# A change to a kernel

A Trainium2 kernel in raw Bass. Each change is traced through the code before it is run; then its result is given, and at the end why.

## The kernel

This version passes the check below. Parts that the changes do not touch are left out, as marked.

~~~python
import concourse.bass as bass
from concourse import mybir
from contextlib import ExitStack
FIELDS = 26
EMB = 32
HC = 128
P = 128
QUADS = P // EMB
SLOTS = 2
RING = 4
HALF = FIELDS // 2
B1, B2 = 7, HALF - 7
VARS = FIELDS + 1
ONE = HALF
VW0 = HALF + 1
LOOK0, LOOKS = 21, 2
CUTS = 3
DENSE_CUTS = ((0, 0), (0, 1), (0, 2), None, (1, 0), (1, 1), (2, 0), (2, 1))
def tri(n):
    return n * (n + 1) // 2
def tri_row(n, a):
    return a * n - a * (a - 1) // 2
U_T1 = 0
U_T2 = U_T1 + tri(B1)
U_11 = U_T2 + tri(B2)
U_X = U_11 + 1
U_1U = U_X + B1 * B2
U_ROWS = U_1U + HALF
W_T1 = 0
W_T2 = W_T1 + tri(B1)
W_X = W_T2 + tri(B2)
W_ROWS = W_X + B1 * B2
COL_W = U_ROWS
COL_X = COL_W + W_ROWS
COLS = COL_X + HALF * HALF
U_TO_U = 22
U_TO_W = U_X - U_TO_U
W_TO_W = P - W_ROWS - U_TO_W
W_TO_P = W_X - W_TO_W
P_PER = P // W_TO_P
P_TILES = -(-HALF // P_PER)
X_PER = P // HALF
X_TILES = -(-HALF // X_PER)
FIRST_U, FIRST_W, FIRST_P, FIRST_X, M_TILES = 0, 1 + HALF, 2 + 2 * HALF, 2 + 2 * HALF + P_TILES, \
    2 + 2 * HALF + P_TILES + X_TILES
def m_rows(m):
    if m < FIRST_W:
        return U_ROWS + (U_TO_U if m > FIRST_U else 0)
    if m < FIRST_P:
        return P if m < FIRST_P - 1 else W_ROWS
    if m < FIRST_X:
        return W_TO_P * min(P_PER, HALF - P_PER * (m - FIRST_P))
    return HALF * min(X_PER, HALF - X_PER * (m - FIRST_X))
PER_BANK = 512 // (VARS * QUADS)
BANKS = EMB // PER_BANK
FILLS = 2 * BANKS
def dlrm_tower(nc, dense_t, ids, look_ids, look_tables, tables, w_top1, b_top1, w_top2, b_top2, w_top3, w1, b1, w2, b2, y):
    fp32 = mybir.dt.float32
    fp32r = mybir.dt.float32r
    bf16 = mybir.dt.bfloat16
    i32 = mybir.dt.int32
    ALU = mybir.AluOpType
    ACT = mybir.ActivationFunctionType
    batch = dense_t.shape[1]
    n_dense = dense_t.shape[0]
    tiles = batch // P
    rows = P
    m1 = w_top1.shape[1] // P
    m2 = w_top2.shape[1] // P
    look_per = -(-look_tables.shape[1] // P)
    look_parts = look_tables.shape[1] // look_per
    assert FILLS % RING == 0 and tiles % SLOTS == 0 and 2 * HC + n_dense == w_top1.shape[0]
    assert look_per * look_parts == look_tables.shape[1] and HALF <= LOOK0 <= FIELDS - LOOKS
    assert COLS <= 512 and m1 * rows <= 512 and m2 * P <= 512 and n_dense * len(DENSE_CUTS) == P
    ctx = ExitStack()
    with ctx:
        def sb(name, shape, dt=fp32):
            return ctx.enter_context(nc.sbuf_tensor(name, shape, dt))
        def ps(name, shape):
            return ctx.enter_context(nc.psum_tensor(name, shape, fp32))
        def sem(name):
            return ctx.enter_context(nc.semaphore(name))
        ids_all = sb("ids_all", [P, tiles, FIELDS], i32)
        idx = [sb(f"idx{s}", [P, FIELDS], i32) for s in range(SLOTS)]
        gath = [sb(f"gath{s}", [P, FIELDS, EMB]) for s in range(SLOTS)]
        look_ids_sb = sb("look_ids_sb", [P, LOOKS, rows], i32)
        look_rows = sb("look_rows", [P, look_per], i32)
        look_rest = sb("look_rest", [P, LOOKS, look_per, EMB])
        look_cuts = sb("look_cuts", [P, LOOKS, look_per, CUTS, EMB], bf16)
        hits = sb("hits", [P, LOOKS, look_per, rows], bf16)
        emb_t = [sb(f"emb_t{s}", [P, EMB, VARS]) for s in range(SLOTS)]
        diag = [sb(f"diag{s}", [P, EMB, VARS, QUADS]) for s in range(SLOTS)]
        v_space = sb("v_space", [P, FIELDS * COLS])
        v = v_space[:, :].rearrange("p (j c) -> p j c", c=COLS)
        prod = [[sb("prod_u0", [P, EMB, U_ROWS])[:, :, :], sb("prod_w0", [P, EMB, W_ROWS])[:, :, :]],
                [sb("prod_u1", [P, EMB, U_ROWS])[:, :, :],
                 v_space[:, 0:EMB * W_ROWS].rearrange("p (c x) -> p c x", x=W_ROWS)]]
        mom = sb("mom", [P, M_TILES, rows])
        inner = [sb("inner_u", [U_X, HALF, rows]), sb("inner_w", [W_X, HALF, rows])]
        fold_w = sb("fold_w", [P, M_TILES, HC])
        w1_sb = sb("w1_sb", [P, FIELDS, FIELDS])
        w1_pairs = sb("w1_pairs", [P, COLS])
        w2_sb = fold_w[:, 0:FIELDS, :]
        b2_sb = sb("b2_sb", [P, 1])
# ... lines 105 to 118 left out
        h2_sb = sb("h2_sb", [P, m2 * P])
        y_sb = sb("y_sb", [P, tiles])
        spare = mom[:, :, :].rearrange("p m b -> p (m b)")
        dense_in = spare[:, 0:batch]
        wt2_in = spare[:, batch:batch + m1 * m2 * P].rearrange("p (k m) -> p k m", k=m1)
        wt1_dense_in = spare[0:n_dense, batch + m1 * m2 * P:batch + m1 * (m2 + 1) * P]
        wt1_dense_cuts = inner[1][0:n_dense, :, :].rearrange("p j b -> p (j b)").bitcast(bf16)[
            :, 0:CUTS * m1 * P].rearrange("p (c m) -> p c m", c=CUTS)
        bank = [ps(f"bank{i}", [P, 512]) for i in range(RING)]
        z_ps = ps("z_ps", [P, 2, rows])
        h1_ps = ps("h1_ps", [P, m1, rows])
        h2_ps = ps("h2_ps", [P, m2 * P])
        look_ps = ps("look_ps", [P, LOOKS, CUTS, EMB])
        ids_loaded = sem("ids_loaded")
        w1_loaded = sem("w1_loaded")
        w2_loaded = sem("w2_loaded")
        mlp_loaded = sem("mlp_loaded")
        cut_loaded = sem("cut_loaded")
        look_table_loaded = sem("look_table_loaded")
        look_ids_loaded = sem("look_ids_loaded")
        consts_set = sem("consts_set")
        ident_zeroed = sem("ident_zeroed")
        ident_set = sem("ident_set")
        w1_diag_set = sem("w1_diag_set")
        w1_summed = sem("w1_summed")
        v_filled = sem("v_filled")
        v_copied = sem("v_copied")
# ... lines 146 to 150 left out
        look_rows_set = sem("look_rows_set")
        cut_made = sem("cut_made")
        rest_made = sem("rest_made")
        dense_cut = sem("dense_cut")
        dense_rest = sem("dense_rest")
        wt1_dense_cut = sem("wt1_dense_cut")
        wt1_dense_rest = sem("wt1_dense_rest")
        wt1_dense_zeroed = sem("wt1_dense_zeroed")
        wt1_dense_moved = sem("wt1_dense_moved")
        wt2_cut = sem("wt2_cut")
# ... lines 161 to 164 left out
        hits_ready = sem("hits_ready")
        looked_up = sem("looked_up")
        look_copied = sem("look_copied")
# ... lines 168 to 184 left out
        y_weighed = sem("y_weighed")
        y_ready = sem("y_ready")
        y_stored = sem("y_stored")
        W1_LOADS, MLP_LOADS, CUT_LOADS = 2, 4, 2 + len(DENSE_CUTS)
        CONSTS = 3 * SLOTS
        PARTS = 2
        joined_u = v[:, HALF:, COL_X:COL_X + U_ROWS + U_TO_U]
        joined_w = v[:, 0:HALF, COL_X:COL_X + P]
# ... lines 193 to 204 left out
        TRIANGLES = ((U_T1, B1, 0), (U_T2, B2, B1), (COL_W + W_T1, B1, HALF), (COL_W + W_T2, B2, HALF + B1))
        block = ctx.enter_context(nc.Block())
        @block.sync
        def _(sp):
            sp.dma_start(ids_all[:, :, :], ids).then_inc(ids_loaded, 16)
            sp.dma_start(w1_sb[:, :, :], w1).then_inc(w1_loaded, 16)
            sp.dma_start(w1_pairs[:, U_11:U_11 + 1], b1).then_inc(w1_loaded, 16)
            sp.dma_start(w2_sb[:, :, :], w2).then_inc(w2_loaded, 16)
            sp.dma_start(b2_sb[:, :], b2).then_inc(w2_loaded, 16)
            sp.dma_start(look_rest[0:look_parts, :, :, :],
                         look_tables.rearrange("f (p i) k -> p f i k", i=look_per)).then_inc(look_table_loaded, 16)
            def load_look_ids(t):
                sp.dma_start(look_ids_sb[:, :, :],
                             look_ids[bass.ds(t, 1), :, :].broadcast_to([P, LOOKS, rows])).then_inc(
                                 look_ids_loaded, 16)
            load_look_ids(0)
            sp.dma_start(wt1[:, :, :], w_top1[0:2 * HC, :].rearrange("(k p) m -> p k m", p=P)).then_inc(mlp_loaded, 16)
            for slot in range(len(DENSE_CUTS)):
                sp.dma_start(dense_in[slot * n_dense:(slot + 1) * n_dense, :], dense_t).then_inc(cut_loaded, 16)
            sp.dma_start(wt1_dense_in, w_top1[2 * HC:2 * HC + n_dense, :]).then_inc(cut_loaded, 16)
            sp.dma_start(wt2_in, w_top2.rearrange("(k p) m -> p k m", p=P)).then_inc(cut_loaded, 16)
            sp.dma_start(wt3[:, :], w_top3.broadcast_to([P, m2 * P])).then_inc(mlp_loaded, 16)
            sp.dma_start(bt1[:, :], b_top1).then_inc(mlp_loaded, 16)
            sp.dma_start(bt2[:, :], b_top2.broadcast_to([P, m2 * P])).then_inc(mlp_loaded, 16)
            def move(tile, lane, src, signal):
                sp.dma_start(mom[lane:lane + src.shape[0], tile, :], src).then_inc(signal, 16)
            def move_u(t):
                sp.wait_ge(bank_emptied, PARTS * (FILLS * t + BANKS))
                move(slice(FIRST_U + 1, FIRST_W), U_ROWS, inner[0][0:U_TO_U, :, :], u_moved)
                move(slice(FIRST_W, FIRST_P - 1), W_ROWS, inner[0][U_TO_U:U_X, :, :], w_moved)
                for k in range(X_PER):
                    n = len(range(k, HALF, X_PER))
                    move(slice(FIRST_X, FIRST_X + n), k * HALF,
                         mom[U_1U:U_ROWS, FIRST_U + 1 + k:FIRST_W:X_PER, :], x_moved)
            def move_w(t):
                sp.wait_ge(bank_emptied, PARTS * FILLS * (t + 1))
                move(slice(FIRST_W, FIRST_P - 1), W_ROWS + U_TO_W, inner[1][0:W_TO_W, :, :], w_moved)
                for k in range(P_PER):
                    n = len(range(k, HALF, P_PER))
                    move(slice(FIRST_P, FIRST_P + n), k * W_TO_P, inner[1][W_TO_W:W_X, k::P_PER, :], p_moved)
            def next_look_ids(t):
                sp.wait_ge(hits_ready, t)
                load_look_ids(t)
            def tile(t):
                if not (isinstance(t, int) and t + 2 >= tiles):
                    next_look_ids(t + 2)
                move_u(t)
                move_w(t)
            next_look_ids(1)
            sp.wait_ge(wt1_dense_cut, CUTS)
            sp.wait_ge(wt1_dense_zeroed, 1)
            for slot, parts in enumerate(DENSE_CUTS):
                if parts is not None:
                    sp.dma_start(wt1_dense[slot * n_dense:(slot + 1) * n_dense, :],
                                 wt1_dense_cuts[:, parts[1], :]).then_inc(wt1_dense_moved, 16)
            next_look_ids(2)
            move_u(0)
# ... lines 262 to 265 left out
            tile(tiles - 1)
            sp.wait_ge(y_ready, tiles)
            sp.dma_start(y, y_sb[:, :]).then_inc(y_stored, 16)
            sp.wait_ge(y_stored, 16)
        @block.gpsimd
        def _(pool):
            def gather(t, s, free):
                if free is not None:
                    pool.wait_ge(transposed, free)
                nc.gpsimd.tensor_copy(idx[s][:, :], ids_all[:, t, :]).then_inc(idx_staged, 1)
                pool.wait_ge(idx_staged, t + 1)
                pool.sem_inc(tile_begun, 1)
                for f in range(HALF):
                    nc.gpsimd.indirect_dma_start(
                        gath[s][:, f, :], None, tables[f],
                        bass.IndirectOffsetOnAxis(idx[s][:, f:f + 1], 0)).then_inc(gathered_u[s], 16)
                for f in [*range(HALF, LOOK0), *range(LOOK0 + LOOKS, FIELDS)]:
                    nc.gpsimd.indirect_dma_start(
                        gath[s][:, f, :], None, tables[f],
                        bass.IndirectOffsetOnAxis(idx[s][:, f:f + 1], 0)).then_inc(gathered_w[s], 16)
            nc.gpsimd.iota(look_rows[:, :], pattern=[[1, look_per]], base=0,
                           channel_multiplier=look_per).then_inc(look_rows_set, 1)
            nc.gpsimd.memset(ident[:, :], 0.0).then_inc(ident_zeroed, 1)
            pool.wait_ge(ident_zeroed, 1)
            nc.gpsimd.affine_select(out=ident[:, :], in_=ident[:, :], compare_op=ALU.not_equal, fill=1.0, base=0,
                                    pattern=[[-1, P]], channel_multiplier=1).then_inc(ident_set, 1)
            pool.wait_ge(ids_loaded, 16)
            for s in range(SLOTS):
                gather(s, s, None)
            with pool.Fori(1, tiles // SLOTS) as n:
                for s in range(SLOTS):
                    gather(SLOTS * n + s, s, 2 * (SLOTS * (n - 1) + s + 1))
        @block.scalar
        def _(act):
            act.wait_ge(w1_loaded, 16 * W1_LOADS)
            for first, size, field in TRIANGLES:
                for a in range(size):
                    col = first + tri_row(size, a)
                    last = nc.scalar.copy(w1_pairs[:, col:col + 1], w1_sb[:, field + a, field + a:field + a + 1])
            last.then_inc(w1_diag_set, 1)
            act.wait_ge(w2_loaded, 32)
            nc.scalar.mul(b2_k[:, :], b2_sb[:, :], float(EMB)).then_inc(b2_scaled, 1)
            for j in range(FIELDS):
                act.wait_ge(v_filled, j + 1)
                nc.scalar.copy(v[:, j, :], bank[j % RING][:, 0:COLS]).then_inc(v_copied, 1)
            def copy_fold_w():
                for k, (size, at, sources) in enumerate(lots):
                    act.wait_ge(wt_filled, k + 1)
                    nc.scalar.copy(fold_w[0:size, at:at + len(sources), :],
                                   bank[k % RING][0:size, 0:len(sources) * HC].rearrange(
                                       "p (j h) -> p j h", h=HC)).then_inc(wt_copied, 1)
            act.wait_ge(mlp_loaded, 16 * MLP_LOADS)
            act.wait_ge(b2_scaled, 1)
            def empty_banks(t, i):
                for k in range(BANKS):
                    fill = BANKS * i + k
                    act.wait_ge(bank_filled, FILLS * t + fill + 1)
                    at = k * PER_BANK * QUADS
                    src = bank[fill % RING][:, 0:PER_BANK * VARS * QUADS].rearrange(
                        "p (g j r) -> p j g r", j=VARS, r=QUADS)
                    size, first, own, same = [(U_ROWS, FIRST_U, slice(ONE, VARS), slice(0, ONE)),
                                              (W_ROWS, FIRST_W, slice(0, ONE + 1), slice(VW0, VARS))][i]
                    dst = mom[0:size, first:first + HALF + 1, at:at + PER_BANK * QUADS]
                    nc.scalar.copy(dst.rearrange("p j (g r) -> p j g r", r=QUADS),
                                   src[0:size, own]).then_inc(bank_emptied, 1)
                    size = [U_X, W_X][i]
                    dst = inner[i][0:size, :, at:at + PER_BANK * QUADS]
                    nc.scalar.copy(dst.rearrange("p j (g r) -> p j g r", r=QUADS),
                                   src[0:size, same]).then_inc(bank_emptied, 1)
            def relu_h1(t):
                act.wait_ge(h1_filled, t + 1)
                if not (isinstance(t, int) and t == 0):
                    act.wait_ge(h1_lo_ready, t)
                    act.wait_ge(h2_filled, t)
                for m in range(m1):
                    last = nc.scalar.activation(h1_sb[:, m, :], h1_ps[:, m, :], ACT.Relu, bias=bt1[:, m:m + 1])
                last.then_inc(h1_ready, 1)
                act.wait_ge(h1_ready, t + 1)
                nc.scalar.copy(h1_hi[:, :, :], h1_sb[:, :, :]).then_inc(h1_hi_ready, 1)
            def copy_z(t):
                act.wait_ge(z_filled, t + 1)
                nc.scalar.copy(z_sb[:, 0, :], z_ps[:, 0, :])
                nc.scalar.activation(z_sb[:, 1, :], z_ps[:, 1, :], ACT.Identity, bias=b2_k[:, :]).then_inc(z_copied, 1)
            act.wait_ge(dense_cut, CUTS)
            act.wait_ge(wt2_cut, 2)
            act.wait_ge(wt1_dense_moved, 16 * sum(parts is not None for parts in DENSE_CUTS))
            for i in range(2):
                empty_banks(0, i)
            copy_fold_w()
            copy_z(0)
            def tile(t):
                act.wait_ge(z_filled, t)
                empty_banks(t, 0)
                relu_h1(t - 1)
                empty_banks(t, 1)
                copy_z(t)
            with act.Fori(1, tiles) as t:
                tile(t)
            relu_h1(tiles - 1)
        @block.vector
        def _(dve):
            for s in range(SLOTS):
                nc.vector.memset(emb_t[s][:, :, ONE:VW0], 1.0).then_inc(consts_set, 1)
                nc.vector.memset(diag[s][:, :, :, :], 0.0).then_inc(consts_set, 1)
                nc.vector.memset(prod[s][0][:, :, U_11:U_X], 1.0).then_inc(consts_set, 1)
            nc.vector.memset(wt1_dense[:, :], 0.0).then_inc(wt1_dense_zeroed, 1)
            nc.vector.memset(w1_pairs[:, U_1U:U_ROWS], 0.0)
            dve.wait_ge(w1_loaded, 16 * W1_LOADS)
            for first, pf in ((U_X, 0), (COL_W + W_X, HALF)):
                qf = pf + B1
# ... lines 376 to 382 left out
            for first, size, field in TRIANGLES:
                for a in range(size - 1):
                    col = first + tri_row(size, a) + 1
                    f = field + a
                    last = nc.vector.tensor_tensor(
                        w1_pairs[:, col:col + size - 1 - a], w1_sb[:, f, f + 1:field + size],
                        w1_sb[:, f + 1:field + size, f], ALU.add)
            last.then_inc(w1_summed, 1)
            def fold():
                cross = v[:, :, COL_X:].rearrange("p j (w u) -> p j w u", u=HALF)
# ... lines 393 to 432 left out
                for kept, left in second:
                    last = nc.vector.tensor_tensor(kept, kept, left, ALU.add)
                last.then_inc(v_added, 1)
                dve.wait_ge(v_added, 2)
                v_u, v_w = v[:, 0:HALF, :], v[:, HALF:, :]
                nc.vector.tensor_copy(joined_u[:, :, 0:U_ROWS], v_w[:, :, 0:U_ROWS])
# ... lines 439 to 441 left out
                nc.vector.tensor_copy(joined_w[:, :, W_ROWS + U_TO_W:],
                                      v_w[:, :, COL_W:COL_W + W_TO_W]).then_inc(v_joined, 1)
                dve.wait_ge(v_joined, 1)
                for k in range(P_PER):
                    n = len(range(k, HALF, P_PER))
                    last = nc.vector.tensor_copy(joined_p[:, 0:n, k * W_TO_P:(k + 1) * W_TO_P],
                                                 v_w[:, k::P_PER, COL_W + W_TO_W:COL_W + W_X])
                last.then_inc(v_joined, 1)
            def cut_bf16(value, part, made, left):
                for i in range(CUTS):
                    if i:
                        dve.wait_ge(made, i)
                        nc.vector.tensor_tensor(value(i), value(i), part(i - 1), ALU.subtract).then_inc(left, 1)
                        dve.wait_ge(left, i)
                    nc.vector.tensor_copy(part(i), value(i)).then_inc(made, 1)
            def cut_look_tables():
                dve.wait_ge(look_table_loaded, 16)
                cut_bf16(lambda i: look_rest[0:look_parts, :, :, :], lambda i: look_cuts[0:look_parts, :, :, i, :],
                         cut_made, rest_made)
            def cut_mlp():
                dve.wait_ge(cut_loaded, 16 * CUT_LOADS)
                cut_bf16(lambda i: wt1_dense_in, lambda i: wt1_dense_cuts[:, i, :], wt1_dense_cut, wt1_dense_rest)
                first = [next(s for s, parts in enumerate(DENSE_CUTS) if parts and parts[0] == i) * n_dense
                         for i in range(CUTS)]
                for i in range(CUTS):
                    value, part = dense_in[first[i]:, :], dense[first[i]:, :]
                    if i:
                        dve.wait_ge(dense_cut, i)
                        nc.vector.tensor_tensor(value, value, part, ALU.subtract).then_inc(dense_rest, 1)
                        dve.wait_ge(dense_rest, i)
                    nc.vector.tensor_copy(part, value).then_inc(dense_cut, 1)
                nc.vector.tensor_copy(wt2_hi[:, :, :], wt2_in).then_inc(wt2_cut, 1)
                dve.wait_ge(wt2_cut, 1)
                nc.vector.tensor_tensor(wt2_lo[:, :, :], wt2_in, wt2_hi[:, :, :].bitcast(fp32),
                                        ALU.subtract).then_inc(wt2_cut, 1)
            def cut_h1(t):
                dve.wait_ge(h1_hi_ready, t + 1)
                nc.vector.tensor_tensor(h1_lo[:, :, :], h1_sb[:, :, :], h1_hi[:, :, :].bitcast(fp32),
                                        ALU.subtract).then_inc(h1_lo_ready, 1)
            def last_layer(t):
                dve.wait_ge(h2_filled, t + 1)
                if not (isinstance(t, int) and t == 0):
                    dve.wait_ge(y_ready, t)
                nc.vector.tensor_tensor(h2_sb[:, :], h2_ps[:, :], bt2[:, :], ALU.add).then_inc(h2_copied, 1)
                dve.wait_ge(h2_copied, t + 1)
                nc.vector.scalar_tensor_tensor(h2_sb[:, :], h2_sb[:, :], 0.0, wt3[:, :], ALU.max,
                                               ALU.mult).then_inc(y_weighed, 1)
                dve.wait_ge(y_weighed, t + 1)
                nc.vector.tensor_reduce(y_sb[:, bass.ds(t, 1)], h2_sb[:, :], mybir.AxisListType.X,
                                        ALU.add).then_inc(y_ready, 1)
            def find(t):
                dve.wait_ge(look_ids_loaded, 16 * (t + 1))
                shape = [look_parts, LOOKS, look_per, rows]
                nc.vector.tensor_tensor(
                    hits[0:look_parts, :, :, :],
                    look_ids_sb[0:look_parts, :, :].unsqueeze(2).broadcast_to(shape),
                    look_rows[0:look_parts, :].unsqueeze(1).unsqueeze(3).broadcast_to(shape),
                    ALU.is_equal).then_inc(hits_ready, 1)
            def tile_in(t, s, turn, free):
                dve.wait_ge(looked_up, t + 1)
                nc.vector.tensor_reduce(gath[s][:, LOOK0:LOOK0 + LOOKS, :],
                                        look_ps[:, :, :, :].rearrange("p f c k -> p f k c"),
                                        mybir.AxisListType.X, ALU.add).then_inc(look_copied, 1)
                if not (isinstance(t, int) and t + 1 == tiles):
                    find(t + 1)
                for half, gathered, field, at in ((0, gathered_u, 0, 0), (1, gathered_w, HALF, VW0)):
                    dve.wait_ge(gathered[s], 16 * (HALF - half * LOOKS) * (turn + 1))
                    if half:
                        dve.wait_ge(look_copied, t + 1)
                    nc.vector.transpose(emb_t[s][:, :, at:at + HALF].rearrange("p c j -> p j c"),
                                        gath[s][:, field:field + HALF, :]).then_inc(transposed, 1)
                    dve.wait_ge(transposed, 2 * t + half + 1)
                    if free is not None and half == 0:
                        dve.wait_ge(bank_filled, free)
                    places = slice(at, at + HALF) if half else slice(at, ONE + 1)
                    for r in range(QUADS):
                        q = slice(EMB * r, EMB * (r + 1))
                        nc.vector.tensor_copy(diag[s][q, :, places, r], emb_t[s][q, :, places]).then_inc(
                            diag_ready, 1)
                    if half == 0:
                        products_u(s)
                if isinstance(t, int) and t == 1:
                    dve.wait_ge(wt_filled, len(lots))
                products_w(s)
            def products(s, i, t1, t2, x, at):
                e = emb_t[s]
                out = prod[s][i]
                for t, n, lo in ((t1, B1, at), (t2, B2, at + B1)):
                    for a in range(n):
                        col = t + tri_row(n, a)
                        nc.vector.tensor_tensor(
                            out[:, :, col:col + n - a], e[:, :, lo + a:lo + a + 1].broadcast_to([P, EMB, n - a]),
                            e[:, :, lo + a:lo + n], ALU.mult)
                last = nc.vector.tensor_tensor(
                    out[:, :, x:x + B1 * B2].rearrange("p c (a b) -> p c a b", b=B2),
                    e[:, :, at:at + B1].unsqueeze(3).broadcast_to([P, EMB, B1, B2]),
                    e[:, :, at + B1:at + HALF].unsqueeze(2).broadcast_to([P, EMB, B1, B2]), ALU.mult)
                if i == 0:
                    last = nc.vector.tensor_copy(out[:, :, U_1U:U_ROWS], e[:, :, 0:HALF])
                last.then_inc(prod_ready[i], 1)
            def products_u(s):
                products(s, 0, U_T1, U_T2, U_X, 0)
            def products_w(s):
                products(s, 1, W_T1, W_T2, W_X, VW0)
            dve.wait_ge(consts_set, CONSTS)
            cut_look_tables()
            dve.wait_ge(look_rows_set, 1)
            find(0)
            cut_mlp()
            dve.wait_ge(mlp_loaded, 16 * MLP_LOADS)
            tile_in(0, 0, 0, None)
            fold()
            tile_in(1, 1, 0, None)
            def tile(t, s, turn, free):
                tile_in(t, s, turn, free)
                if not (isinstance(t, int) and t < 3):
                    last_layer(t - 3)
                cut_h1(t - 2)
# ... lines 560 to 570 left out
            last_layer(tiles - 1)
        @block.tensor
        def _(pe):
            pe.wait_ge(w2_loaded, 32)
            pe.wait_ge(w1_diag_set, 1)
            pe.wait_ge(w1_summed, 1)
            for j in range(FIELDS):
                if j >= RING:
                    pe.wait_ge(v_copied, j - RING + 1)
                nc.tensor.matmul(bank[j % RING][:, 0:COLS], w2_sb[:, j, :], w1_pairs[:, :],
                                 start=True, stop=True).then_inc(v_filled, 1)
            def transpose_fold_w():
                pe.wait_ge(v_joined, 2)
                pe.wait_ge(ident_set, 1)
                pe.wait_ge(bank_emptied, PARTS * FILLS)
                for k, (size, _, sources) in enumerate(lots):
                    if k >= RING:
                        pe.wait_ge(wt_copied, k - RING + 1)
                    for g, src in enumerate(sources):
                        last = nc.tensor.transpose(bank[k % RING][0:size, g * HC:(g + 1) * HC], src, ident[:, :])
                    last.then_inc(wt_filled, 1)
                pe.wait_ge(wt_copied, len(lots))
            def look_up(t):
                pe.wait_ge(hits_ready, t + 1)
                if isinstance(t, int) and t == 0:
                    pe.wait_ge(cut_made, CUTS)
                else:
                    pe.wait_ge(look_copied, t)
                for f in range(LOOKS):
                    for i in range(look_per):
                        last = nc.tensor.matmul(look_ps[:, f, :, :], hits[0:look_parts, f, i, :],
                                                look_cuts[0:look_parts, f, i, :, :],
                                                start=(i == 0), stop=(i == look_per - 1))
                last.then_inc(looked_up, 1)
            def moments(t, s, i):
                first = isinstance(t, int) and t == 0
                size = W_ROWS if i else U_ROWS
                if i == 0:
                    pe.wait_ge(diag_ready, 2 * QUADS * (t + 1))
                pe.wait_ge(prod_ready[i], t + 1)
                for k in range(BANKS):
                    fill = BANKS * i + k
                    if not (first and fill < RING):
                        pe.wait_ge(bank_emptied, PARTS * (FILLS * t + fill - RING + 1))
                    for g in range(PER_BANK):
                        at = g * VARS * QUADS
                        last = nc.tensor.matmul(bank[fill % RING][0:size, at:at + VARS * QUADS],
                                                prod[s][i][:, k * PER_BANK + g, :],
                                                diag[s][:, k * PER_BANK + g, :, :], start=True, stop=True)
                    last.then_inc(bank_filled, 1)
            cubic_u = list(range(FIRST_U + 1, FIRST_W))
            cubic_w = list(range(FIRST_W, FIRST_P - 1))
            cubic_p = list(range(FIRST_P, FIRST_X))
            quadratic = [FIRST_U, FIRST_P - 1] + list(range(FIRST_X, M_TILES))
            def contract(z, tiles_of_z, part):
                for m in part:
                    last = nc.tensor.matmul(z_ps[:, z, :], fold_w[0:m_rows(m), m, :], mom[0:m_rows(m), m, :],
                                            start=(m == tiles_of_z[0]), stop=(m == tiles_of_z[-1]))
                return last
            def contract_u(t):
                pe.wait_ge(bank_emptied, PARTS * (FILLS * t + BANKS))
                pe.wait_ge(u_moved, 16 * (t + 1))
                contract(1, cubic_u + cubic_w + cubic_p, cubic_u)
            def contract_rest(t):
                pe.wait_ge(bank_emptied, PARTS * FILLS * (t + 1))
                pe.wait_ge(w_moved, 32 * (t + 1))
                contract(1, cubic_u + cubic_w + cubic_p, cubic_w)
                pe.wait_ge(p_moved, 16 * P_PER * (t + 1))
                contract(1, cubic_u + cubic_w + cubic_p, cubic_p)
                pe.wait_ge(x_moved, 16 * X_PER * (t + 1))
                contract(0, quadratic, quadratic).then_inc(z_filled, 1)
            def layer1(t):
                pe.wait_ge(z_copied, t + 1)
                if not (isinstance(t, int) and t == 0):
                    pe.wait_ge(h1_ready, t)
                for m in range(m1):
                    cols = slice(m * P, (m + 1) * P)
                    for k in range(2):
                        nc.tensor.matmul(h1_ps[:, m, :], wt1[:, k, cols], z_sb[:, k, :], start=(k == 0), stop=False)
                    last = nc.tensor.matmul(h1_ps[:, m, :], wt1_dense[:, cols], dense[:, bass.ds(t * rows, rows)],
                                            start=False, stop=True)
                last.then_inc(h1_filled, 1)
            def layer2(t):
                pe.wait_ge(h1_lo_ready, t + 1)
                if not (isinstance(t, int) and t == 0):
                    pe.wait_ge(h2_copied, t)
                terms = [(h, w) for k in range(m1) for h, w in ((h1_hi[:, k, :], wt2_hi[:, k, :]),
                                                                (h1_hi[:, k, :], wt2_lo[:, k, :]),
                                                                (h1_lo[:, k, :], wt2_hi[:, k, :]))]
                for i, (h, w) in enumerate(terms):
                    last = nc.tensor.matmul(h2_ps[:, :], h, w, start=(i == 0), stop=(i == len(terms) - 1))
                last.then_inc(h2_filled, 1)
            look_up(0)
            look_up(1)
            pe.wait_ge(v_copied, FIELDS)
            for i in range(2):
                moments(0, 0, i)
            transpose_fold_w()
            contract_u(0)
            contract_rest(0)
            pe.wait_ge(mlp_loaded, 16 * MLP_LOADS)
            pe.wait_ge(wt1_dense_moved, 16 * sum(parts is not None for parts in DENSE_CUTS))
            pe.wait_ge(dense_cut, CUTS)
            pe.wait_ge(wt2_cut, 2)
            def tile(t, s):
                if not (isinstance(t, int) and t + 1 == tiles):
                    look_up(t + 1)
                moments(t, s, 0)
                if not (isinstance(t, int) and t < 2):
                    layer2(t - 2)
                layer1(t - 1)
                moments(t, s, 1)
                contract_u(t)
                contract_rest(t)
            tile(1, 1)
# ... lines 686 to 693 left out
def kernel(**inputs):
# ... lines 695 to 699 left out
    batch = a["ids"].shape[0]
    ids = a["ids"].reshape(batch // P, EMB, QUADS, FIELDS).transpose(2, 1, 0, 3).reshape(P, batch // P, FIELDS)
    look = slice(LOOK0, LOOK0 + LOOKS)
    arrays = {"dense_t": a["dense_ctx"].T, "ids": ids, "look_ids": ids[:, :, look].transpose(1, 2, 0),
              "look_tables": np.stack([a[f"tbl_{f}"] for f in range(FIELDS)[look]])}
    for f in [*range(LOOK0), *range(LOOK0 + LOOKS, FIELDS)]:
        arrays[f"tbl_{f}"] = a[f"tbl_{f}"]
    arrays["w_top1"] = a["W_top1"]
    arrays["b_top1"] = a["b_top1"].reshape(-1, P).T
# ... lines 709 to 715 left out
    arrays = {f"in_{k}": np.ascontiguousarray(x) for k, x in arrays.items()}
    ap = {k[3:]: nc.dram_tensor(k, x.shape, mybir.dt.from_np(x.dtype), kind="ExternalInput").ap()
          for k, x in arrays.items()}
    y = nc.dram_tensor("y", (P, batch // P), mybir.dt.float32, kind="ExternalOutput").ap()
    dlrm_tower(nc, ap["dense_t"], ap["ids"], ap["look_ids"], ap["look_tables"], [ap.get(f"tbl_{f}") for f in range(FIELDS)], ap["w_top1"], ap["b_top1"],
               ap["w_top2"], ap["b_top2"], ap["w_top3"], ap["w1"], ap["b1"], ap["w2"], ap["b2"], y)
    r = run_bass_kernel_spmd(nc, [arrays], core_ids=[0])
    return r.results[0]["y"].T.reshape(batch, 1)
~~~

## The check

Each version is built for the chip and then run in the instruction-level simulator with its race detector on. The run must end, and the outputs must be finite and agree with the reference within bounds. A version can fail by a data race, a semaphore race, a deadlock, NaN or inf, wrong values, a read of memory that it has not written, or a refusal by the build. The simulator fills memory that was never written with NaN and refuses most reads of bytes that still belong to an earlier tile.

## Change 1, to the kernel above

~~~diff
--- before.py
+++ after.py
@@ -13,7 +13,7 @@
 VARS = FIELDS + 1
 ONE = HALF
 VW0 = HALF + 1
-LOOK0, LOOKS = 21, 2
+LOOK0, LOOKS = 21, 3
 CUTS = 3
 DENSE_CUTS = ((0, 0), (0, 1), (0, 2), None, (1, 0), (1, 1), (2, 0), (2, 1))
 def tri(n):
@@ -54,7 +54,7 @@
 PER_BANK = 512 // (VARS * QUADS)
 BANKS = EMB // PER_BANK
 FILLS = 2 * BANKS
-def dlrm_tower(nc, dense_t, ids, look_ids, look_tables, tables, w_top1, b_top1, w_top2, b_top2, w_top3, w1, b1, w2, b2, y):
+def dlrm_tower(nc, dense_t, ids, look_ids, tables, w_top1, b_top1, w_top2, b_top2, w_top3, w1, b1, w2, b2, y):
     fp32 = mybir.dt.float32
     fp32r = mybir.dt.float32r
     bf16 = mybir.dt.bfloat16
@@ -67,10 +67,12 @@
     rows = P
     m1 = w_top1.shape[1] // P
     m2 = w_top2.shape[1] // P
-    look_per = -(-look_tables.shape[1] // P)
-    look_parts = look_tables.shape[1] // look_per
+    look_per = [-(-tables[LOOK0 + f].shape[0] // P) for f in range(LOOKS)]
+    look_parts = tables[LOOK0].shape[0] // look_per[0]
+    look_at = [sum(look_per[:f]) for f in range(LOOKS)]
+    look_rows_all = sum(look_per)
     assert FILLS % RING == 0 and tiles % SLOTS == 0 and 2 * HC + n_dense == w_top1.shape[0]
-    assert look_per * look_parts == look_tables.shape[1] and HALF <= LOOK0 <= FIELDS - LOOKS
+    assert all(look_per[f] * look_parts == tables[LOOK0 + f].shape[0] for f in range(LOOKS)) and HALF <= LOOK0 <= FIELDS - LOOKS
     assert COLS <= 512 and m1 * rows <= 512 and m2 * P <= 512 and n_dense * len(DENSE_CUTS) == P
     ctx = ExitStack()
     with ctx:
@@ -84,10 +86,9 @@
         idx = [sb(f"idx{s}", [P, FIELDS], i32) for s in range(SLOTS)]
         gath = [sb(f"gath{s}", [P, FIELDS, EMB]) for s in range(SLOTS)]
         look_ids_sb = sb("look_ids_sb", [P, LOOKS, rows], i32)
-        look_rows = sb("look_rows", [P, look_per], i32)
-        look_rest = sb("look_rest", [P, LOOKS, look_per, EMB])
-        look_cuts = sb("look_cuts", [P, LOOKS, look_per, CUTS, EMB], bf16)
-        hits = sb("hits", [P, LOOKS, look_per, rows], bf16)
+        look_rows = sb("look_rows", [P, look_rows_all], i32)
+        look_cuts = sb("look_cuts", [P, look_rows_all, CUTS, EMB], bf16)
+        hits = sb("hits", [P, look_rows_all, rows], bf16)
         emb_t = [sb(f"emb_t{s}", [P, EMB, VARS]) for s in range(SLOTS)]
         diag = [sb(f"diag{s}", [P, EMB, VARS, QUADS]) for s in range(SLOTS)]
         v_space = sb("v_space", [P, FIELDS * COLS])
@@ -98,7 +99,6 @@
         mom = sb("mom", [P, M_TILES, rows])
         inner = [sb("inner_u", [U_X, HALF, rows]), sb("inner_w", [W_X, HALF, rows])]
         fold_w = sb("fold_w", [P, M_TILES, HC])
-        w1_sb = sb("w1_sb", [P, FIELDS, FIELDS])
         w1_pairs = sb("w1_pairs", [P, COLS])
         w2_sb = fold_w[:, 0:FIELDS, :]
         b2_sb = sb("b2_sb", [P, 1])
@@ -119,11 +119,17 @@
         h2_sb = sb("h2_sb", [P, m2 * P])
         y_sb = sb("y_sb", [P, tiles])
         spare = mom[:, :, :].rearrange("p m b -> p (m b)")
-        dense_in = spare[:, 0:batch]
-        wt2_in = spare[:, batch:batch + m1 * m2 * P].rearrange("p (k m) -> p k m", k=m1)
-        wt1_dense_in = spare[0:n_dense, batch + m1 * m2 * P:batch + m1 * (m2 + 1) * P]
-        wt1_dense_cuts = inner[1][0:n_dense, :, :].rearrange("p j b -> p (j b)").bitcast(bf16)[
-            :, 0:CUTS * m1 * P].rearrange("p (c m) -> p c m", c=CUTS)
+        place = [0]
+        def early(parts, size):
+            place[0] += size
+            return spare[0:parts, place[0] - size:place[0]]
+        w1_sb = early(P, FIELDS * FIELDS).rearrange("p (i j) -> p i j", j=FIELDS)
+        look_rest = early(P, look_rows_all * EMB).rearrange("p (i k) -> p i k", k=EMB)
+        wt1_dense_in = early(n_dense, m1 * P)
+        wt1_dense_cuts = early(n_dense, CUTS * m1 * P // 2).bitcast(bf16).rearrange("p (c m) -> p c m", c=CUTS)
+        spare1 = prod[1][0].rearrange("p c x -> p (c x)")
+        dense_in = spare1[:, 0:batch]
+        wt2_in = spare1[:, batch:batch + m1 * m2 * P].rearrange("p (k m) -> p k m", k=m1)
         bank = [ps(f"bank{i}", [P, 512]) for i in range(RING)]
         z_ps = ps("z_ps", [P, 2, rows])
         h1_ps = ps("h1_ps", [P, m1, rows])
@@ -134,6 +140,7 @@
         w2_loaded = sem("w2_loaded")
         mlp_loaded = sem("mlp_loaded")
         cut_loaded = sem("cut_loaded")
+        wt1_dense_loaded = sem("wt1_dense_loaded")
         look_table_loaded = sem("look_table_loaded")
         look_ids_loaded = sem("look_ids_loaded")
         consts_set = sem("consts_set")
@@ -185,8 +192,8 @@
         y_weighed = sem("y_weighed")
         y_ready = sem("y_ready")
         y_stored = sem("y_stored")
-        W1_LOADS, MLP_LOADS, CUT_LOADS = 2, 4, 2 + len(DENSE_CUTS)
-        CONSTS = 3 * SLOTS
+        W1_LOADS, MLP_LOADS, CUT_LOADS = 2, 4, 1 + len(DENSE_CUTS)
+        CONSTS = 3
         PARTS = 2
         joined_u = v[:, HALF:, COL_X:COL_X + U_ROWS + U_TO_U]
         joined_w = v[:, 0:HALF, COL_X:COL_X + P]
@@ -211,17 +218,19 @@
             sp.dma_start(w1_pairs[:, U_11:U_11 + 1], b1).then_inc(w1_loaded, 16)
             sp.dma_start(w2_sb[:, :, :], w2).then_inc(w2_loaded, 16)
             sp.dma_start(b2_sb[:, :], b2).then_inc(w2_loaded, 16)
-            sp.dma_start(look_rest[0:look_parts, :, :, :],
-                         look_tables.rearrange("f (p i) k -> p f i k", i=look_per)).then_inc(look_table_loaded, 16)
+            for f in range(LOOKS):
+                sp.dma_start(look_rest[0:look_parts, look_at[f]:look_at[f] + look_per[f], :],
+                             tables[LOOK0 + f].rearrange("(p i) k -> p i k", p=look_parts)).then_inc(
+                                 look_table_loaded, 16)
             def load_look_ids(t):
                 sp.dma_start(look_ids_sb[:, :, :],
                              look_ids[bass.ds(t, 1), :, :].broadcast_to([P, LOOKS, rows])).then_inc(
                                  look_ids_loaded, 16)
             load_look_ids(0)
+            sp.dma_start(wt1_dense_in, w_top1[2 * HC:2 * HC + n_dense, :]).then_inc(wt1_dense_loaded, 16)
             sp.dma_start(wt1[:, :, :], w_top1[0:2 * HC, :].rearrange("(k p) m -> p k m", p=P)).then_inc(mlp_loaded, 16)
             for slot in range(len(DENSE_CUTS)):
                 sp.dma_start(dense_in[slot * n_dense:(slot + 1) * n_dense, :], dense_t).then_inc(cut_loaded, 16)
-            sp.dma_start(wt1_dense_in, w_top1[2 * HC:2 * HC + n_dense, :]).then_inc(cut_loaded, 16)
             sp.dma_start(wt2_in, w_top2.rearrange("(k p) m -> p k m", p=P)).then_inc(cut_loaded, 16)
             sp.dma_start(wt3[:, :], w_top3.broadcast_to([P, m2 * P])).then_inc(mlp_loaded, 16)
             sp.dma_start(bt1[:, :], b_top1).then_inc(mlp_loaded, 16)
@@ -243,7 +252,7 @@
                     n = len(range(k, HALF, P_PER))
                     move(slice(FIRST_P, FIRST_P + n), k * W_TO_P, inner[1][W_TO_W:W_X, k::P_PER, :], p_moved)
             def next_look_ids(t):
-                sp.wait_ge(hits_ready, t)
+                sp.wait_ge(hits_ready, LOOKS * t)
                 load_look_ids(t)
             def tile(t):
                 if not (isinstance(t, int) and t + 2 >= tiles):
@@ -283,8 +292,9 @@
                     nc.gpsimd.indirect_dma_start(
                         gath[s][:, f, :], None, tables[f],
                         bass.IndirectOffsetOnAxis(idx[s][:, f:f + 1], 0)).then_inc(gathered_w[s], 16)
-            nc.gpsimd.iota(look_rows[:, :], pattern=[[1, look_per]], base=0,
-                           channel_multiplier=look_per).then_inc(look_rows_set, 1)
+            for f in range(LOOKS):
+                nc.gpsimd.iota(look_rows[:, look_at[f]:look_at[f] + look_per[f]], pattern=[[1, look_per[f]]], base=0,
+                               channel_multiplier=look_per[f]).then_inc(look_rows_set, 1)
             nc.gpsimd.memset(ident[:, :], 0.0).then_inc(ident_zeroed, 1)
             pool.wait_ge(ident_zeroed, 1)
             nc.gpsimd.affine_select(out=ident[:, :], in_=ident[:, :], compare_op=ALU.not_equal, fill=1.0, base=0,
@@ -346,8 +356,7 @@
                 act.wait_ge(z_filled, t + 1)
                 nc.scalar.copy(z_sb[:, 0, :], z_ps[:, 0, :])
                 nc.scalar.activation(z_sb[:, 1, :], z_ps[:, 1, :], ACT.Identity, bias=b2_k[:, :]).then_inc(z_copied, 1)
-            act.wait_ge(dense_cut, CUTS)
-            act.wait_ge(wt2_cut, 2)
+            act.wait_ge(cut_made, CUTS)
             act.wait_ge(wt1_dense_moved, 16 * sum(parts is not None for parts in DENSE_CUTS))
             for i in range(2):
                 empty_banks(0, i)
@@ -355,8 +364,8 @@
             copy_z(0)
             def tile(t):
                 act.wait_ge(z_filled, t)
+                relu_h1(t - 1)
                 empty_banks(t, 0)
-                relu_h1(t - 1)
                 empty_banks(t, 1)
                 copy_z(t)
             with act.Fori(1, tiles) as t:
@@ -364,12 +373,11 @@
             relu_h1(tiles - 1)
         @block.vector
         def _(dve):
-            for s in range(SLOTS):
+            def set_consts(s):
                 nc.vector.memset(emb_t[s][:, :, ONE:VW0], 1.0).then_inc(consts_set, 1)
                 nc.vector.memset(diag[s][:, :, :, :], 0.0).then_inc(consts_set, 1)
-                nc.vector.memset(prod[s][0][:, :, U_11:U_X], 1.0).then_inc(consts_set, 1)
+            nc.vector.memset(w1_pairs[:, U_1U:U_ROWS], 0.0)
             nc.vector.memset(wt1_dense[:, :], 0.0).then_inc(wt1_dense_zeroed, 1)
-            nc.vector.memset(w1_pairs[:, U_1U:U_ROWS], 0.0)
             dve.wait_ge(w1_loaded, 16 * W1_LOADS)
             for first, pf in ((U_X, 0), (COL_W + W_X, HALF)):
                 qf = pf + B1
@@ -455,12 +463,14 @@
                         dve.wait_ge(left, i)
                     nc.vector.tensor_copy(part(i), value(i)).then_inc(made, 1)
             def cut_look_tables():
-                dve.wait_ge(look_table_loaded, 16)
-                cut_bf16(lambda i: look_rest[0:look_parts, :, :, :], lambda i: look_cuts[0:look_parts, :, :, i, :],
+                dve.wait_ge(look_table_loaded, 16 * LOOKS)
+                cut_bf16(lambda i: look_rest[0:look_parts, :, :], lambda i: look_cuts[0:look_parts, :, i, :],
                          cut_made, rest_made)
-            def cut_mlp():
+            def cut_wt1_dense():
+                dve.wait_ge(wt1_dense_loaded, 16)
+                cut_bf16(lambda i: wt1_dense_in, lambda i: wt1_dense_cuts[:, i, :], wt1_dense_cut, wt1_dense_rest)
+            def cut_dense_wt2():
                 dve.wait_ge(cut_loaded, 16 * CUT_LOADS)
-                cut_bf16(lambda i: wt1_dense_in, lambda i: wt1_dense_cuts[:, i, :], wt1_dense_cut, wt1_dense_rest)
                 first = [next(s for s, parts in enumerate(DENSE_CUTS) if parts and parts[0] == i) * n_dense
                          for i in range(CUTS)]
                 for i in range(CUTS):
@@ -491,20 +501,22 @@
                                         ALU.add).then_inc(y_ready, 1)
             def find(t):
                 dve.wait_ge(look_ids_loaded, 16 * (t + 1))
-                shape = [look_parts, LOOKS, look_per, rows]
-                nc.vector.tensor_tensor(
-                    hits[0:look_parts, :, :, :],
-                    look_ids_sb[0:look_parts, :, :].unsqueeze(2).broadcast_to(shape),
-                    look_rows[0:look_parts, :].unsqueeze(1).unsqueeze(3).broadcast_to(shape),
-                    ALU.is_equal).then_inc(hits_ready, 1)
+                for f in range(LOOKS):
+                    shape = [look_parts, look_per[f], rows]
+                    these = slice(look_at[f], look_at[f] + look_per[f])
+                    nc.vector.tensor_tensor(
+                        hits[0:look_parts, these, :], look_ids_sb[0:look_parts, f:f + 1, :].broadcast_to(shape),
+                        look_rows[0:look_parts, these].unsqueeze(2).broadcast_to(shape),
+                        ALU.is_equal).then_inc(hits_ready, 1)
             def tile_in(t, s, turn, free):
-                dve.wait_ge(looked_up, t + 1)
-                nc.vector.tensor_reduce(gath[s][:, LOOK0:LOOK0 + LOOKS, :],
-                                        look_ps[:, :, :, :].rearrange("p f c k -> p f k c"),
-                                        mybir.AxisListType.X, ALU.add).then_inc(look_copied, 1)
-                if not (isinstance(t, int) and t + 1 == tiles):
-                    find(t + 1)
                 for half, gathered, field, at in ((0, gathered_u, 0, 0), (1, gathered_w, HALF, VW0)):
+                    if half:
+                        dve.wait_ge(looked_up, t + 1)
+                        nc.vector.tensor_reduce(gath[s][:, LOOK0:LOOK0 + LOOKS, :],
+                                                look_ps[:, :, :, :].rearrange("p f c k -> p f k c"),
+                                                mybir.AxisListType.X, ALU.add).then_inc(look_copied, 1)
+                        if not (isinstance(t, int) and t + 1 == tiles):
+                            find(t + 1)
                     dve.wait_ge(gathered[s], 16 * (HALF - half * LOOKS) * (turn + 1))
                     if half:
                         dve.wait_ge(look_copied, t + 1)
@@ -543,15 +555,23 @@
                 products(s, 0, U_T1, U_T2, U_X, 0)
             def products_w(s):
                 products(s, 1, W_T1, W_T2, W_X, VW0)
+            set_consts(0)
+            nc.vector.memset(prod[0][0][:, :, U_11:U_X], 1.0).then_inc(consts_set, 1)
+            cut_look_tables()
+            dve.wait_ge(look_rows_set, LOOKS)
+            find(0)
+            cut_wt1_dense()
             dve.wait_ge(consts_set, CONSTS)
-            cut_look_tables()
-            dve.wait_ge(look_rows_set, 1)
-            find(0)
-            cut_mlp()
-            dve.wait_ge(mlp_loaded, 16 * MLP_LOADS)
             tile_in(0, 0, 0, None)
             fold()
+            set_consts(1)
+            cut_dense_wt2()
+            dve.wait_ge(dense_cut, CUTS)
+            dve.wait_ge(wt2_cut, 2)
+            nc.vector.memset(prod[1][0][:, :, U_11:U_X], 1.0).then_inc(consts_set, 1)
+            dve.wait_ge(consts_set, 2 * CONSTS)
             tile_in(1, 1, 0, None)
+            dve.wait_ge(mlp_loaded, 16 * MLP_LOADS)
             def tile(t, s, turn, free):
                 tile_in(t, s, turn, free)
                 if not (isinstance(t, int) and t < 3):
@@ -571,14 +591,6 @@
             last_layer(tiles - 1)
         @block.tensor
         def _(pe):
-            pe.wait_ge(w2_loaded, 32)
-            pe.wait_ge(w1_diag_set, 1)
-            pe.wait_ge(w1_summed, 1)
-            for j in range(FIELDS):
-                if j >= RING:
-                    pe.wait_ge(v_copied, j - RING + 1)
-                nc.tensor.matmul(bank[j % RING][:, 0:COLS], w2_sb[:, j, :], w1_pairs[:, :],
-                                 start=True, stop=True).then_inc(v_filled, 1)
             def transpose_fold_w():
                 pe.wait_ge(v_joined, 2)
                 pe.wait_ge(ident_set, 1)
@@ -591,16 +603,16 @@
                     last.then_inc(wt_filled, 1)
                 pe.wait_ge(wt_copied, len(lots))
             def look_up(t):
-                pe.wait_ge(hits_ready, t + 1)
+                pe.wait_ge(hits_ready, LOOKS * (t + 1))
                 if isinstance(t, int) and t == 0:
                     pe.wait_ge(cut_made, CUTS)
                 else:
                     pe.wait_ge(look_copied, t)
                 for f in range(LOOKS):
-                    for i in range(look_per):
-                        last = nc.tensor.matmul(look_ps[:, f, :, :], hits[0:look_parts, f, i, :],
-                                                look_cuts[0:look_parts, f, i, :, :],
-                                                start=(i == 0), stop=(i == look_per - 1))
+                    for i in range(look_per[f]):
+                        last = nc.tensor.matmul(look_ps[:, f, :, :], hits[0:look_parts, look_at[f] + i, :],
+                                                look_cuts[0:look_parts, look_at[f] + i, :, :],
+                                                start=(i == 0), stop=(i == look_per[f] - 1))
                 last.then_inc(looked_up, 1)
             def moments(t, s, i):
                 first = isinstance(t, int) and t == 0
@@ -660,7 +672,16 @@
                 for i, (h, w) in enumerate(terms):
                     last = nc.tensor.matmul(h2_ps[:, :], h, w, start=(i == 0), stop=(i == len(terms) - 1))
                 last.then_inc(h2_filled, 1)
-            look_up(0)
+            pe.wait_ge(w2_loaded, 32)
+            pe.wait_ge(w1_diag_set, 1)
+            pe.wait_ge(w1_summed, 1)
+            for j in range(FIELDS):
+                if j == HALF:
+                    look_up(0)
+                if j >= RING:
+                    pe.wait_ge(v_copied, j - RING + 1)
+                nc.tensor.matmul(bank[j % RING][:, 0:COLS], w2_sb[:, j, :], w1_pairs[:, :],
+                                 start=True, stop=True).then_inc(v_filled, 1)
             look_up(1)
             pe.wait_ge(v_copied, FIELDS)
             for i in range(2):
@@ -675,10 +696,10 @@
             def tile(t, s):
                 if not (isinstance(t, int) and t + 1 == tiles):
                     look_up(t + 1)
-                moments(t, s, 0)
                 if not (isinstance(t, int) and t < 2):
                     layer2(t - 2)
                 layer1(t - 1)
+                moments(t, s, 0)
                 moments(t, s, 1)
                 contract_u(t)
                 contract_rest(t)
@@ -700,9 +721,8 @@
     batch = a["ids"].shape[0]
     ids = a["ids"].reshape(batch // P, EMB, QUADS, FIELDS).transpose(2, 1, 0, 3).reshape(P, batch // P, FIELDS)
     look = slice(LOOK0, LOOK0 + LOOKS)
-    arrays = {"dense_t": a["dense_ctx"].T, "ids": ids, "look_ids": ids[:, :, look].transpose(1, 2, 0),
-              "look_tables": np.stack([a[f"tbl_{f}"] for f in range(FIELDS)[look]])}
-    for f in [*range(LOOK0), *range(LOOK0 + LOOKS, FIELDS)]:
+    arrays = {"dense_t": a["dense_ctx"].T, "ids": ids, "look_ids": ids[:, :, look].transpose(1, 2, 0)}
+    for f in range(FIELDS):
         arrays[f"tbl_{f}"] = a[f"tbl_{f}"]
     arrays["w_top1"] = a["W_top1"]
     arrays["b_top1"] = a["b_top1"].reshape(-1, P).T
@@ -717,7 +737,7 @@
     ap = {k[3:]: nc.dram_tensor(k, x.shape, mybir.dt.from_np(x.dtype), kind="ExternalInput").ap()
           for k, x in arrays.items()}
     y = nc.dram_tensor("y", (P, batch // P), mybir.dt.float32, kind="ExternalOutput").ap()
-    dlrm_tower(nc, ap["dense_t"], ap["ids"], ap["look_ids"], ap["look_tables"], [ap.get(f"tbl_{f}") for f in range(FIELDS)], ap["w_top1"], ap["b_top1"],
+    dlrm_tower(nc, ap["dense_t"], ap["ids"], ap["look_ids"], [ap[f"tbl_{f}"] for f in range(FIELDS)], ap["w_top1"], ap["b_top1"],
                ap["w_top2"], ap["b_top2"], ap["w_top3"], ap["w1"], ap["b1"], ap["w2"], ap["b2"], y)
     r = run_bass_kernel_spmd(nc, [arrays], core_ids=[0])
     return r.results[0]["y"].T.reshape(batch, 1)
~~~

### Trace

1. Hunks in diff order.
   - `LOOKS` becomes 3. `look_per` becomes a list, with `look_at` and `look_rows_all`.
   - `look_rows`, `look_cuts` and `hits` become flat over `look_rows_all`.
   - `w1_sb`, `look_rest` and `wt1_dense_cuts` move into `mom`, and `wt1_dense_in` moves inside it. `dense_in` and `wt2_in` move into `prod[1][0]`.
   - `wt1_dense_loaded` is new. `CUT_LOADS` is 9 and `CONSTS` is 3.
   - SP loads one table per look field and waits `LOOKS * t`. Pool issues three iotas.
   - ACT gates `empty_banks(0, ...)` on `cut_made`. Its tile runs `relu_h1` first.
   - DVE splits the constants and the cuts, and moves the look reduce and `find` into half 1.
   - PE puts `look_up(0)` at `j == HALF`, and `layer2`/`layer1` before `moments(t, s, 0)`.
   - The host passes all 26 tables.

2. Sizes. U_X=50, U_1U=92, U_ROWS=105, W_X=49, W_ROWS=91, COLS=365, P_PER=3, X_PER=9, M_TILES=35. `mom` holds 4480 floats per partition. With m1=4 (not printed) the early pieces take 676 + 32R + 512 + 768, which fits while R = `look_rows_all` is at most 78. `prod[1][0]` holds 3360 floats, and `batch + m1*m2*P` must fit. Table sizes and batch are not printed. SBUF loses 2704 bytes of `w1_sb` and the separate `look_rest`, and gains about 448 bytes for each row of the third table. The total cannot be formed.

3. PSUM. `look_ps` is 3*3*32*4 = 1152 bytes, inside one 2 KiB bank. Four ring banks plus z, h1, h2 and look make eight if h1 and h2 take one each, as the asserts require. Does `start` for f=1 clear the bits of f=0? It does, over the bank, but f=0's group has ended by then and only bits are cleared, so its data stays.

4. Could ACT overwrite `mom` while an early tenant is live?
   - `w1_sb`: ACT's reads feed `w1_diag_set` and DVE's reads end at `w1_summed`. PE waits on both before its first matmul, and `bank_filled` follows. `cut_made` is also later on DVE's FIFO queue.
   - `look_rest`: its last reader is the third `tensor_copy`, counted by `act.wait_ge(cut_made, CUTS)`.
   - `wt1_dense_in`: its last reader is the third `wt1_dense_cut`. SP waits for it before issuing the moves.
   - `wt1_dense_cuts`: read by seven DMAs, and ACT waits `wt1_dense_moved` >= 112.
   SP's own moves into `mom` wait on `bank_emptied`, hence on ACT after those gates. All four are ordered.

5. `prod[1][0]`. The DMAs for `dense_in` (8) and `wt2_in` (1) give 144 = 16 * `CUT_LOADS`. DVE reads them in `cut_dense_wt2` and then waits `dense_cut` 3 and `wt2_cut` 2. Only then does it memset column 49 and, in `tile_in(1, ...)`, write products. The old early memset of this buffer is gone, so the staged bytes are not hit. Starts 0, 64 and 96 from `DENSE_CUTS` remain quadrant aligned.

6. Constants. `set_consts(0)` gives 2 and the memset of `prod[0][0]` gives 1, making 3. The second set makes 6, which `2 * CONSTS` waits for. Every column 49, diag and emb_t constant is written before its first use.

7. Look counters. `find(0)` gives `hits_ready` 3, `find(1)` gives 6 and `find(2)` gives 9. SP's `next_look_ids(1)` needs 3 and `(2)` needs 6, so `look_ids_sb` is not overwritten while a find reads it. `look_up(t)` needs 3(t+1). `find(t + 1)` overwrites `hits` after `looked_up` t+1, and `look_up(t + 1)` overwrites `look_ps` after `look_copied` t+1. `look_rows_set` 3 matches the iotas.

8. Gather count. Fields 13..20 and 24, 25 are ten, and 13 - 3 = 10. Fields 21..23 of `gath` are written only by the reduce, ahead of the half-1 transpose that waits on `look_copied`. The transpose of tile t-2 was already waited on by DVE.

9. Start-up deadlock? PE at j=13 stops in `look_up(0)` for `hits_ready` 3 and `cut_made` 3. DVE reaches both after `w1_summed` with no PE wait among the printed lines (376 to 382 are left out). ACT copies `v` freely. DVE half 0 of tile 0 needs only gathers, half 1 needs `looked_up` 1, and `find(1)` needs the second id load. SP issues that on `hits_ready` 3, before its `wt1_dense_cut` wait. PE `look_up(1)` then goes. `fold` is partly left out. `cut_dense_wt2` follows it and PE waits for its counts only before `tile(1, 1)`. `look_up(2)` there needs `find(2)`, in DVE half 1 of tile 1. That half needs `looked_up` 2, already issued, and ids 2, which SP loads before `move_u(0)`. No cycle appears.

10. Does removing ACT's wait on `dense_cut` and `wt2_cut` expose anything? ACT reads neither product, and their staging no longer lies in `mom` or `inner`. PE keeps both waits before `layer1` and `layer2`. `mlp_loaded` on DVE guards `bt2` and `wt3`, first read in `last_layer(0)`, after the moved wait.

11. Steady state, t=5. PE: `look_up(6)` needs `find(6)` in DVE `tile_in(5)`. `layer2(3)` needs `h1_lo_ready` 4 and `h2_copied` 3, from DVE `cut_h1(3)` and `last_layer(2)` after that `tile_in(5)`. Could DVE tile 5 need PE's moments of tile 5, now behind them? It needs `looked_up` 6 from PE tile 4, `bank_filled` for an earlier tile through `free` (the caller is left out), `h2_filled` 3 from PE tile 4, and `h1_hi_ready` 4 from ACT tile 4. None lies in PE tile 5.
    ACT: `z_filled` 5 is PE tile 4. `relu_h1(4)` needs `h1_filled` 5, `h1_lo_ready` 4 and `h2_filled` 4. `layer1(4)` needs `z_copied` 5 (ACT tile 4) and `h1_ready` 4. PE has issued layers 2 and 1 ahead of moments, matching ACT's new order. Moments then wait on `bank_emptied`, which ACT supplies after the relu.
    First trip: ACT t=1 has `h1_lo_ready` >= 0, and `layer1(0)` follows `copy_z(0)`. The last trip skips `look_up` and `find` alike. PE's tail is left out and unchanged.

12. WAR in the new order. `z_sb` is rewritten by `copy_z(t)` after `z_filled` t+1, later on PE than `layer1(t-1)`, and matmuls complete in order. `z_ps` is restarted by `contract_u(t)` after `layer1(t-1)` waited on `z_copied` t. `mom` is rewritten after `z_filled` t, and x_moved, w_moved, p_moved and u_moved were waited on before it.

13. Operands. `hits[...]`, the `f:f+1` broadcast and `look_rows[...].unsqueeze(2)` share shape [look_parts, look_per[f], 128]. The table view `(p i) k` gives row p*look_per+i, matching the iota. The bf16 view has 3*m1*P elements, matching its rearrange.

14. Weighing. The riskiest access is ACT's first write of `mom` over the relocated tenants. `cut_made` and `wt1_dense_moved` close it, with `w1_diag_set` and `w1_summed` through PE for `w1_sb`. The residual risks are the unprinted table sizes against the SBUF space and line 2's bounds, and the left-out buffers. The printed lines point to a pass.

Verdict before the run: it passes the check (chance of passing: 85 in 100).

### Result

The version passed the check.

## Why change 1 passed

A near version deadlocked:

~~~text
DeadlockException: Deadlock detected!
simulate(): machine quiescent with 25 timeline(s) still parked — deadlock:
  core 0 I-1562: parked on SemWait { wait: SyncWait { sync_type: semaphore, id: 136, ant_name: Some("hits_ready"), wait_mode: sem_ge_imm, wait_value: Some(3), wait_reg: None }, receive_overhead_ns: 12 }
  core 0 I-2918: parked on SemWait { wait: SyncWait { sync_type: semaphore, id: 139, ant_name: Some("transposed"), wait_mode: sem_ge_reg, wait_value: None, wait_reg: Some("Pool_tmp_352") }, receive_overhead_ns: 8 }
[cut]
~~~

From that version to this one:

~~~diff
--- before.py
+++ after.py
@@ -556,5 +556,4 @@
             def products_w(s):
                 products(s, 1, W_T1, W_T2, W_X, VW0)
-            dve.wait_ge(consts_set, CONSTS)
             set_consts(0)
             nc.vector.memset(prod[0][0][:, :, U_11:U_X], 1.0).then_inc(consts_set, 1)
~~~

The easiest break was the start of DVE's main sequence. Every increment of `consts_set` comes from DVE itself: `set_consts(0)` gives 2 and the memset of `prod[0][0]` gives 1, so `CONSTS = 3` is met only after those three memsets. In the passing version `dve.wait_ge(consts_set, CONSTS)` stands after them and after `cut_wt1_dense()`, just before `tile_in(0, 0, 0, None)`.

The near version had a further copy of the wait ahead of `set_consts(0)`. The count there is 0, and the engine's instructions that would raise it stand behind the wait, so DVE stops for good. `find(0)` never runs and `hits_ready` stays 0. That matches the first parked line, `hits_ready` at 3, which is likely SP's `next_look_ids(1)` or PE's `look_up(0)`; both wait for 3. No transpose runs either, so Pool parks on `transposed` in its `Fori` gather. DVE's own line is not among the printed ones, but the single differing line pins it.

The rule comes from the code: a wait whose only increments are later on the same in-order queue cannot be met. Before the change the memsets stood in a loop at the head of the DVE block, ahead of the wait, which protected it. A chip run of the near version: not run.

The trace in hindsight. The forecast was right. Step 6 carries the deciding count, "making 3" and then 6 for `2 * CONSTS`. It sums the increments without stating that the first wait stands behind all three memsets, which is exactly what the near version gets wrong. Step 9 has DVE reach `cut_made` and `find(0)`; that holds here, because no wait on `consts_set` lies on that path, but the step does not say so, and the near version's extra wait lies exactly there.

Step 2's "about 448 bytes" omits 4 bytes of `look_rows`: 192 + 256 + 4 = 452. It also leaves out `look_ids_sb`, which grows by 128 * 4 = 512 bytes per partition when `LOOKS` goes from 2 to 3.

Steps 2, 9 and 11 rest partly on left-out lines: table sizes, lines inside `fold`, and the caller's `free`. The pass settles space and progress for this build and simulator run, not behaviour on a chip.

To carry over. When initialisation is moved into helpers called later on an engine, check that each wait on its semaphore stands behind enough increments, if that same engine makes all of them; matching totals are not enough.
